# A change to a kernel

A Trainium2 kernel in Tile. Each change is traced through the code before it is run; then its result is given, and at the end why.

## The inputs

From the reference program:

~~~python
kernel_name = 'mk_decoder_postln_d4_seqx_r4_3a42c5'
~~~

The reference program's inputs, by name, type and shape:

~~~text
x: float32 [2, 1024, 256]
ctx_768: float32 [2, 154, 192]
mask_BxS2_bk0: bool [2, 154]
L0_attn_keys: float32 [4, 512, 256]
L0_attn_values: float32 [4, 512, 256]
L0_attn_attn_mask: bool [4, 512]
L0_attn_mu_r: float32 [256]
L0_attn_mu_k: float32 [256]
L0_attn_mu_v: float32 [256]
L0_attn_mu_g: float32 [256]
L0_attn_mu_a: float32 [256]
L0_attn_mu_d: float32 [256]
L0_attn_dA: float32 [256, 64]
L0_attn_dB: float32 [64, 256]
L0_attn_db: float32 [256]
L0_attn_aA: float32 [256, 64]
L0_attn_aB: float32 [64, 256]
L0_attn_ab: float32 [256]
L0_attn_gA: float32 [256, 64]
L0_attn_gB: float32 [64, 256]
L0_attn_rW1: float32 [256, 307]
L0_attn_rb1: float32 [307]
L0_attn_rW2: float32 [307, 256]
L0_attn_rb2: float32 [256]
L0_attn_kW1: float32 [256, 307]
L0_attn_kb1: float32 [307]
L0_attn_kW2: float32 [307, 256]
L0_attn_kb2: float32 [256]
L0_attn_vW1: float32 [256, 307]
L0_attn_vb1: float32 [307]
L0_attn_vW2: float32 [307, 256]
L0_attn_vb2: float32 [256]
L0_attn_oW1: float32 [256, 307]
L0_attn_ob1: float32 [307]
L0_attn_oW2: float32 [307, 256]
L0_attn_ob2: float32 [256]
L0_attn_rem_mult: float32 [256]
L0_attn_iclr_mix: float32 [256]
L0_attn_bonus_mult: float32 [256]
L0_attn_ln_g: float32 [256]
L0_attn_ln_b: float32 [256]
L0_xattn_wq: float32 [256, 256]
L0_xattn_bq: float32 [256]
L0_xattn_wk: float32 [192, 256]
L0_xattn_bk: float32 [256]
L0_xattn_wv: float32 [192, 256]
L0_xattn_bv: float32 [256]
L0_xattn_wo: float32 [256, 256]
L0_xattn_bo: float32 [256]
L0_ffn_rms_weight: float32 [256]
L0_ffn_gate_w: float32 [8, 256]
L0_ffn_w1: float32 [8, 896, 256]
L0_ffn_w2: float32 [8, 256, 896]
L0_ffn_w3: float32 [8, 896, 256]
L1_attn_Wq: float32 [256, 256]
L1_attn_Wkv: float32 [256, 512]
L1_attn_q_g: float32 [16]
L1_attn_q_b: float32 [16]
L1_attn_k_g: float32 [16]
L1_attn_k_b: float32 [16]
L1_attn_Wwin: float32 [256, 32]
L1_attn_bwin: float32 [32]
L1_attn_Wout: float32 [256, 256]
L1_xattn_Wq: float32 [256, 256]
L1_xattn_bq: float32 [256]
L1_xattn_Wk: float32 [192, 256]
L1_xattn_bk: float32 [256]
L1_xattn_Wv: float32 [192, 256]
L1_xattn_bv: float32 [256]
L1_xattn_Wo: float32 [256, 256]
L1_xattn_bo: float32 [256]
L1_ffn_w1: float32 [1024, 256]
L1_ffn_b1: float32 [1024]
L1_ffn_w2: float32 [256, 1024]
L1_ffn_b2: float32 [256]
L2_attn_q_w: float32 [256, 256]
L2_attn_kv_w: float32 [32, 256]
L2_attn_proj_w: float32 [256, 256]
L2_attn_proj_b: float32 [256]
L2_xattn_Wq: float32 [256, 256]
L2_xattn_bq: float32 [256]
L2_xattn_Wk: float32 [192, 256]
L2_xattn_bk: float32 [256]
L2_xattn_Wv: float32 [192, 256]
L2_xattn_bv: float32 [256]
L2_ffn_rW1: float32 [256, 1024]
L2_ffn_rb1: float32 [1024]
L2_ffn_rW2: float32 [1024, 1024]
L2_ffn_rb2: float32 [1024]
L2_ffn_rW3: float32 [1024, 8]
L2_ffn_rb3: float32 [8]
L2_ffn_eW1: float32 [8, 256, 1024]
L2_ffn_eb1: float32 [8, 1024]
L2_ffn_eW2: float32 [8, 1024, 256]
L2_ffn_eb2: float32 [8, 256]
L3_attn_Wq: float32 [256, 256]
L3_attn_Wkv: float32 [128, 256]
L3_attn_Wproj: float32 [256, 256]
L3_xattn_ln_x_g: float32 [192]
L3_xattn_ln_x_b: float32 [192]
L3_xattn_ln_l_g: float32 [256]
L3_xattn_ln_l_b: float32 [256]
L3_xattn_qn_g: float32 [64]
L3_xattn_kn_g: float32 [64]
L3_xattn_Wq: float32 [256, 256]
L3_xattn_Wkv: float32 [512, 192]
L3_xattn_Wlkv: float32 [512, 256]
L3_xattn_Wo: float32 [256, 256]
L3_xattn_bo: float32 [256]
L3_ffn_W1: float32 [1024, 256]
L3_ffn_b1: float32 [1024]
L3_ffn_W2: float32 [256, 1024]
L3_ffn_b2: float32 [256]
~~~

## The kernel

This version passes the check below. Parts that the changes do not touch are left out, as marked.

~~~python
from contextlib import ExitStack
import numpy as np
import concourse.bass as bass
import concourse.tile as tile
from concourse import mybir
from concourse._compat import with_exitstack
F = mybir.dt.float32
BF = mybir.dt.bfloat16
U8 = mybir.dt.uint8
AF = mybir.ActivationFunctionType
ALU = mybir.AluOpType
AX = mybir.AxisListType
B, S, D = 2, 1024, 256
T = B * S
NT = T // 128
TPB = S // 128
SK, DC = 154, 192
KH = SK // 2
H, HD = 16, 16
E0 = 307
NE = 8
CAP = 160
CH = CAP // 2
ROUND = 12582912.0
SLOT = 5376
# ... lines 26 to 40 left out
def _rows():
    v = [("L0_attn_ob2", D)]
    for l in ("L0", "L1"):
        v += [(f"{l}_xattn_bv", D), (f"{l}_xattn_bo", D)]
    v += [("L1_attn_q_g", HD), ("L1_attn_k_g", HD), ("L1_attn_q_b", HD), ("L1_attn_k_b", HD), ("L1_attn_bwin", 32)]
    v += [("L1_ffn_b1", 1024), ("L1_ffn_b2", D), ("L2_attn_proj_b", D), ("L2_xattn_bv", D)]
    v += [("L2_ffn_rb3", NE), ("L2_ffn_eb2", NE * D), ("L3_xattn_bo", D), ("L3_ffn_b2", D)]
    return v
def _offsets(items, width):
    off, n = {}, 0
    for name, length in items:
        off[name] = n
        n += width(length)
    return off, n
COLS, NCOL = _offsets(_columns(), lambda n: -(-n // 128))
ROWS, NROW = _offsets(_rows(), lambda n: n)
_CONST = [("ident", 128), ("heads", 128), ("ones", 128), ("strict", 128), ("own", 128), ("prev", 128),
          ("sel", 32), ("hmask", 8), ("desc", 8), ("slots", CAP), ("rel", 17), ("eps", 2),
          ("cos", TPB * HD), ("sin", TPB * HD)]
CST, NCST = _offsets(_CONST, lambda n: n)
# ... lines 61 to 63 left out
    one = np.ones((128, 128), bool)
# ... lines 65 to 79 left out
def _layout(inputs):
    g = {k: np.asarray(v) for k, v in inputs.items()}
    g["L3_xattn_qn_g"] = np.tile(g["L3_xattn_qn_g"], 2)
    g["L3_xattn_kn_g"] = np.tile(g["L3_xattn_kn_g"], 2)
# ... lines 84 to 116 left out
    a["L2a_k"] = np.tile(g["L2_attn_kv_w"][:HD], (8, 1)).T
# ... lines 118 to 129 left out
class Decoder:
    def __init__(self, ctx, tc, ins, out):
        self.tc, self.nc, self.ins, self.out = tc, tc.nc, ins, out
        nc = tc.nc
        self.per = ctx.enter_context(tc.tile_pool(name="persist", bufs=1))
        self.wp = ctx.enter_context(tc.tile_pool(name="weights", bufs=2))
        self.sp = ctx.enter_context(tc.tile_pool(name="small", bufs=4))
        PS = bass.MemoryType.PSUM
        self.psa = ctx.enter_context(tc.tile_pool(name="psa", bufs=4, space=PS))
        self.pst = ctx.enter_context(tc.tile_pool(name="pst", bufs=2, space=PS))
        self.pso = ctx.enter_context(tc.tile_pool(name="pso", bufs=2, space=PS))
        per = self.per
        self.cst = per.tile([128, NCST], F, name="cst")
        nc.sync.dma_start(self.cst, ins["consts"])
        self.x = per.tile([128, NT, D], F, name="x")
        for g in range(4):
            nc.sync.dma_start(self.x[:, 4 * g:4 * g + 4],
                              ins["x"][512 * g:512 * (g + 1)].rearrange("(n p) d -> p n d", p=128))
        self.cols = per.tile([128, NCOL], F, name="cols")
        nc.sync.dma_start(self.cols, ins["cols"])
        self.xT = per.tile([128, 2, T], F, name="xT")
        self.ctxT = per.tile([96, 2, B * SK], F, name="ctxT")
        nc.sync.dma_start(self.ctxT, ins["ctxT"].rearrange("(c p) n -> p c n", p=96))
        self.st = per.tile([128, NT, 6], F, name="st")
        self.mv = per.tile([128, NT, 2], F, name="mv")
        self.ident = self.k("ident")
        self.ones_row = self.k("ones")[0:1, :]
        self.flip = 0
    def k(self, name):
        w = dict(_CONST)[name]
        return self.cst[:, CST[name]:CST[name] + w]
    def col(self, name, c=0, p=128):
        o = COLS[name] + c
        return self.cols[:p, o:o + 1]
    def pa(self):
        return self.psa.tile([128, 512], F, name="pa")
    def pt(self):
        return self.pst.tile([128, 512], F, name="pt")
    def po(self):
        return self.pso.tile([128, 512], F, name="po")
    def copy(self, dst, src):
        self.flip ^= 1
        if self.flip:
            self.nc.scalar.copy(dst, src)
        else:
            self.nc.vector.tensor_copy(dst, src)
    def mm(self, out, pairs):
        n = len(pairs)
        for i, (l, r) in enumerate(pairs):
            self.nc.tensor.matmul(out, l, r, start=(i == 0), stop=(i == n - 1))
    def row_pair(self, row, m=128):
        return (self.ones_row[:, :m], row)
    def slot(self):
        return [self.wp.tile([128, SLOT], F, name="w"), 0]
    def load(self, slot, src, p=128):
        K, N = src.shape
        full, rest = divmod(K, p)
        c = full + (1 if rest else 0)
        t, o = slot
        v = t[:, o:o + c * N].rearrange("q (c n) -> q c n", c=c)
        slot[1] = o + c * N
        assert slot[1] <= SLOT
        self.nc.sync.dma_start(v[:p, :full], src[:full * p].rearrange("(c q) n -> q c n", q=p))
        if rest:
            self.nc.sync.dma_start(v[:rest, full], src[full * p:])
        return v
    def rows(self, slot, name, n):
        t, o = slot
        slot[1] = o + n
        assert slot[1] <= SLOT
        self.nc.sync.dma_start(t[0:1, o:o + n], self.ins["rows"][:, ROWS[name]:ROWS[name] + n])
        return t[0:1, o:o + n]
    def rows_all(self, slot, name, n):
        t, o = slot
        slot[1] = o + n
        assert slot[1] <= SLOT
        self.nc.sync.dma_start(t[:, o:o + n],
                               self.ins["rows"][0:1, ROWS[name]:ROWS[name] + n].to_broadcast([128, n]))
        return t[:, o:o + n]
    def transpose_pair(self, src):
        ps = self.pt()
        for c in range(2):
            self.nc.tensor.transpose(ps[:, c * 128:(c + 1) * 128], src[:, c * 128:(c + 1) * 128], self.ident)
        return ps[:, 0:256].rearrange("p (c t) -> p c t", c=2)
    def make_xT(self):
        for i in range(NT):
            self.copy(self.xT[:, :, i * 128:(i + 1) * 128], self.transpose_pair(self.x[:, i]))
    def xt(self, c, i):
        return self.xT[:, c, i * 128:(i + 1) * 128]
    def features(self, dst, w, func, bias, src=None, kp=128, n=T, step=512):
        src = self.xT if src is None else src
        for t0 in range(0, n, step):
            t1 = min(n, t0 + step)
            for m in range(2):
                ps = self.pa()
                self.mm(ps[:, :t1 - t0], [(w[:kp, c, m * 128:(m + 1) * 128], src[:kp, c, t0:t1]) for c in range(2)])
                if bias is None:
                    self.copy(dst[:, m, t0:t1], ps[:, :t1 - t0])
                else:
                    self.nc.scalar.activation(dst[:, m, t0:t1], ps[:, :t1 - t0], func, bias=self.col(bias, m))
    def residual(self, i, ps):
        self.nc.vector.tensor_tensor(self.x[:, i], self.x[:, i], ps, ALU.add)
        self.stats(i)
    def stats(self, i):
        self.nc.vector.bn_stats(self.st[:, i], self.x[:, i])
        self.nc.vector.bn_aggr(self.mv[:, i], self.st[:, i])
    def rstd(self, dst, var, eps):
        self.nc.scalar.activation(dst, var, AF.Sqrt, bias=eps)
        self.nc.vector.reciprocal(dst, dst)
    @property
    def eps5(self):
        return self.k("eps")[:, 0:1]
    @property
    def eps6(self):
        return self.k("eps")[:, 1:2]
    def post_norm(self):
        nc = self.nc
        r = self.sp.tile([128, NT], F, name="rs")
        self.rstd(r, self.mv[:, :, 1], self.eps5)
        for i in range(NT):
            nc.vector.tensor_scalar(self.x[:, i], self.x[:, i], self.mv[:, i, 0:1], r[:, i:i + 1], ALU.subtract, ALU.mult)
# ... lines 251 to 267 left out
    EC = ((0, 128), (128, 128), (256, E0 - 256))
    def hidden(self, h, w1, b1, src, n):
        for m, (o, e) in enumerate(self.EC):
            ps = self.pa()
            self.mm(ps[:e, :n], [(w1[:, c, o:o + e], src[:, c]) for c in range(2)])
            self.nc.scalar.activation(h[:e, m], ps[:e, :n], AF.Gelu, bias=self.col(b1, m, e))
    def l0_attn(self, w, after_loads):
        nc, tc = self.nc, self.tc
        self.make_xT()
        with ExitStack() as cx:
            dram = cx.enter_context(tc.tile_pool(name="l0dram", bufs=1, space=bass.MemoryType.DRAM))
            scr = {n: dram.tile([B, D, S], F, name="s_" + n) for n in ("b", "d", "n", "v", "k", "r", "bonus")}
            with tc.tile_pool(name="l0a", bufs=2) as p:
                for blk in range(4):
                    b, t0 = divmod(blk * 512, S)
                    self.l0_inputs(w, p, scr, b, t0)
            after_loads()
            self.l0_scan(w, scr, cx)
    def mixed(self, dst, mu, src):
        for c in range(2):
            self.nc.vector.tensor_scalar(dst[:, c], src[:, c], self.col(mu, c), None, ALU.add)
    def l0_inputs(self, w, p, scr, b, t0):
        nc = self.nc
        N = 512
        src = self.xT[:, :, b * S + t0:b * S + t0 + N]
        big = lambda name, bufs=1: p.tile([128, 2, N], F, name=name, bufs=bufs)
        v3 = {}
        for m in "kvr":
            xm = big("xm", 2)
            self.mixed(xm, "L0_attn_mu_" + m, src)
            h = p.tile([128, 3, N], F, name="h", bufs=2)
# ... lines 299 to 306 left out
        for m in "ad":
# ... lines 308 to 311 left out
            low[m] = p.tile([64, N], F, name="low", bufs=2)
# ... lines 313 to 323 left out
        nc.scalar.activation(dec, dec, AF.Exp, scale=-0.7408182206817179)
# ... lines 325 to 349 left out
    def l0_scan(self, w, scr, cx):
        nc, tc = self.nc, self.tc
        p = cx.enter_context(tc.tile_pool(name="l0s", bufs=2))
        TB, HB = 64, 32
        wide = {n: scr[n].rearrange("b (h j) t -> (b h) j t", h=H) for n in "bdnv"}
        quart = {n: scr[n].rearrange("b (h q j) t -> (b h) q j t", h=H, q=4) for n in "kr"}
        S0 = p.tile([128, 4, HD], F, name="S0")
        nc.vector.memset(S0, 0.0)
        prev = S0
        po = None
        for t0 in range(0, S, TB):
            raw = {}
            for n in "bdnv":
                raw[n] = p.tile([128, HD, TB], F, name="raw_" + n, bufs=1)
                for q in range(4):
                    nc.sync.dma_start(raw[n][32 * q:32 * q + 32], wide[n][:, :, t0:t0 + TB])
            for n in "kr":
                raw[n] = p.tile([128, 4, TB], F, name="raw_" + n)
# ... lines 368 to 370 left out
            for n in "bdn":
                seq[n] = p.tile([128, TB, HD], F, name="seq_" + n)
                nc.scalar.copy(seq[n], raw[n].rearrange("p j t -> p t j"))
            if t0 % 128 == 0:
                po = p.tile([128, 128, HD], F, name="poT")
            for u0 in range(0, TB, HB):
                hb = p.tile([128, HB, 4, HD], F, name="hb")
# ... lines 378 to 381 left out
                for u in range(HB):
                    at = lambda n: seq[n][:, u0 + u].unsqueeze(1).to_broadcast([128, 4, HD])
                    m = p.tile([128, 4, HD], F, name="m")
                    nc.vector.tensor_tensor(m, prev, at("b"), ALU.mult)
                    y = p.tile([128, 4, HD], F, name="y")
                    nc.vector.tensor_tensor(y, prev, at("d"), ALU.mult)
                    tau = p.tile([128, 4], F, name="tau")
                    nc.vector.tensor_reduce(tau, m, AX.X, ALU.add)
                    nc.vector.tensor_tensor(y, y, hb[:, u], ALU.add)
                    z = p.tile([128, 4, HD], F, name="z")
# ... lines 392 to 394 left out
                S0 = p.tile([128, 4, HD], F, name="S0")
# ... lines 396 to 399 left out
                g2 = p.tile([128, HB, 2, HD], F, name="g2", bufs=1)
# ... lines 401 to 405 left out
    def l0_output(self, w, p, scr, po, s):
        nc = self.nc
        bon = p.tile([128, B, 2, 128], F, name="bonus", bufs=1)
        for b in range(B):
            nc.gpsimd.dma_start(bon[:, b], scr["bonus"][b, :, s * 128:(s + 1) * 128].rearrange("(c q) t -> q c t", q=128))
        ps = self.pa()
# ... lines 412 to 418 left out
        y = p.tile([128, B, D], F, name="yo", bufs=1)
        nc.scalar.copy(y.rearrange("p b (h j) -> p (b h) j", j=HD), ps.rearrange("p (j m) -> p m j", j=HD))
        nc.vector.tensor_tensor(y, y, pb.rearrange("p (b d) -> p b d", b=B), ALU.add)
        st = p.tile([128, B, 6], F, name="yst", bufs=1)
        mv = p.tile([128, B, 2], F, name="ymv", bufs=1)
        rs = p.tile([128, B], F, name="yrs", bufs=1)
# ... lines 425 to 430 left out
        z = p.tile([128, 2, B, 128], F, name="zo", bufs=1)
        xm = p.tile([128, 2, B, 128], F, name="xg", bufs=1)
# ... lines 433 to 445 left out
        low = p.tile([64, 256], F, name="glow", bufs=1)
# ... lines 447 to 450 left out
        gate = p.tile([128, 2, B, 128], F, name="xg", bufs=1)
        nc.scalar.activation(gate.rearrange("p c b t -> p (c b t)"), pg, AF.Sigmoid)
        nc.gpsimd.tensor_tensor(z, z, gate, ALU.mult)
        h = p.tile([128, 3, 256], F, name="ho", bufs=1)
# ... lines 455 to 460 left out
    def load_xattn(self, pre, layer):
        s = self.slot()
        w = {m: self.load(s, self.ins[f"{pre}_w{m}"], 96 if m in "kv" else 128) for m in "qkvo"}
        w["bv"] = self.rows(s, f"{layer}_xattn_bv", D)
        w["bo"] = self.rows(s, f"{layer}_xattn_bo", D)
        return w
    def load_l0_xattn(self):
        return self.load_xattn("L0x", "L0")
    def load_l1_xattn(self):
        return self.load_xattn("L1x", "L1")
    def l0_xattn(self, w, after_loads):
        self.xattn(w, after_loads, "L0", None)
    def l1_xattn(self, w, after_loads):
        self.xattn(w, after_loads, "L1", 40000.0)
    def masked_heads(self, dst, src, n):
        sh = [128, 8, n]
        self.nc.gpsimd.tensor_tensor(dst, src.unsqueeze(1).to_broadcast(sh),
                                     self.k("hmask").unsqueeze(2).to_broadcast(sh), ALU.mult)
    def xattn(self, w, after_loads, layer, clip):
# ... lines 480 to 482 left out
        with ExitStack() as cx:
            p1 = cx.enter_context(tc.tile_pool(name="xa1", bufs=1))
            p = cx.enter_context(tc.tile_pool(name="xa", bufs=2))
            kT = p1.tile([128, 2, B * SK], F, name="kT")
            self.features(kT, w["k"], AF.Identity, f"{layer}_xattn_bk", self.ctxT, 96, B * SK)
            kx = p1.tile([128, B, 2, 8, SK], F, name="kx")
            v = p1.tile([KH, B, 2, H, HD + 1], F, name="v")
# ... lines 490 to 498 left out
            qT = p1.tile([128, 2, T], F, name="qT")
            self.features(qT, w["q"], AF.Identity, f"{layer}_xattn_bq")
            for i in range(NT):
                b = i // TPB
                e = p.tile([128, H, SK], F, name="e")
                mx = p.tile([128, H], F, name="mx")
# ... lines 505 to 517 left out
                eT = p.tile([KH, H, 2, 128], F, name="eT")
# ... lines 519 to 528 left out
    def normalise(self, p, av, heads=H, hd=HD):
        nc = self.nc
        a3 = av[:, :heads * (hd + 1)].rearrange("p (h d) -> p h d", h=heads)
        rs = p.tile([128, heads], F, name="rsum")
        nc.vector.reciprocal(rs, a3[:, :, hd])
        o = p.tile([128, heads * hd], F, name="o")
        nc.vector.tensor_tensor(o.rearrange("p (h d) -> p h d", h=heads), a3[:, :, 0:hd],
                                rs.unsqueeze(2).to_broadcast([128, heads, hd]), ALU.mult)
        return o
    def attend_out(self, p, i, av, wo, bo, heads=H, hd=HD):
        oT = p.tile([128, 2, 128], F, name="oT")
        self.copy(oT, self.transpose_pair(self.normalise(p, av, heads, hd)))
        ps = self.po()
        self.mm(ps[:, :D], [(oT[:, c], wo[:, c]) for c in range(2)] + ([self.row_pair(bo)] if bo is not None else []))
        self.residual(i, ps[:, :D])
    def top2(self, p, lg):
# ... lines 545 to 548 left out
        s = p.tile(sh, F, name="t2s")
        t = p.tile(sh, F, name="t2t")
        r = p.tile([128, NT], F, name="t2r")
# ... lines 552 to 558 left out
        for k in range(2):
            m = p.tile([128, NT], F, name=f"t2m{k}")
            oh = p.tile(sh, F, name=f"t2h{k}")
# ... lines 562 to 571 left out
    def weigh(self, p, m1, m2, h1, h2):
        nc = self.nc
        sh = [128, NT, NE]
        cw = p.tile(sh, F, name="cw")
        t = p.tile(sh, F, name="t2t")
        nc.vector.tensor_tensor(cw, h1, m1.unsqueeze(2).to_broadcast(sh), ALU.mult)
        nc.vector.tensor_tensor(t, h2, m2.unsqueeze(2).to_broadcast(sh), ALU.mult)
        nc.vector.tensor_tensor(cw, cw, t, ALU.add)
        return cw
    def mean_square(self, p, i, dst):
        junk = p.tile([128, D], F, name="junk")
        self.nc.scalar.activation(junk, self.x[:, i], AF.Square, scale=1.0 / 16.0, accum_out=dst[:, i:i + 1])
    IF = 896
    def load_expert0(self, e):
        s = self.slot()
        return [self.load(s, self.ins[f"L0f_{m}"][e]) for m in ("w1", "w3", "w2")]
    def load_l0_ffn(self):
        s = self.slot()
        return {"gate": self.load(s, self.ins["L0f_gate"])}
    def l0_ffn(self, w, after_loads):
        nc, tc = self.nc, self.tc
        ex = self.load_expert0(0)
        with ExitStack() as cx:
            p1 = cx.enter_context(tc.tile_pool(name="f01", bufs=1))
            p = cx.enter_context(tc.tile_pool(name="f0", bufs=2))
            ms = p1.tile([128, NT], F, name="ms")
# ... lines 598 to 600 left out
            lg = p1.tile([128, NT, NE], F, name="lg")
            hT = self.xT
            for i in range(NT):
                hx = p.tile([128, D], F, name="hx")
# ... lines 605 to 613 left out
            tot = p1.tile([128, NT], F, name="tot")
# ... lines 615 to 619 left out
            NC = self.IF // 128
            for e in range(NE):
# ... lines 622 to 626 left out
                for g in range(4):
                    cols = slice(g * 512, (g + 1) * 512)
                    hid = p.tile([128, NC, 512], F, name="hid")
                    for m in range(NC):
# ... lines 631 to 634 left out
                        a = p.tile([128, 512], F, name="a")
# ... lines 636 to 645 left out
    def load_l1_attn(self):
        s = self.slot()
        w = {m: self.load(s, self.ins[f"L1a_{m}"]) for m in ("Wq", "Wkv", "Wwin", "Wout")}
        w["bwin"] = self.rows(s, "L1_attn_bwin", 32)
        w["gain"] = self.rows_all(s, "L1_attn_q_g", 32)
        w["bias"] = self.rows_all(s, "L1_attn_q_b", 32)
        return w
    def l1_attn(self, w, after_loads):
# ... lines 654 to 656 left out
        W = 17
        PADS = S + W - 1
        with ExitStack() as cx:
            dram = cx.enter_context(tc.tile_pool(name="w1dram", bufs=1, space=bass.MemoryType.DRAM))
            p1 = cx.enter_context(tc.tile_pool(name="w1a", bufs=1))
            kd = [dram.tile([PADS, D], F, name=f"kd{b}") for b in range(B)]
            vd = [dram.tile([PADS, D], F, name=f"vd{b}") for b in range(B)]
            q = p1.tile([128, NT, D], F, name="q")
            pen = p1.tile([128, NT, W, H], F, name="pen")
            with tc.tile_pool(name="w1b", bufs=2) as p, tc.tile_pool(name="w1c", bufs=1) as pb:
                zero = pb.tile([8, D], F, name="zero")
# ... lines 668 to 672 left out
                kk = pb.tile([128, NT, D], F, name="kk")
                mean = pb.tile([128, NT, 2, H], F, name="mean")
                var = pb.tile([128, NT, 2, H], F, name="var")
                wp = pb.tile([128, NT, 2, H], F, name="wp")
                heads = lambda a: a.rearrange("p (h d) -> p h d", h=H)
                for i in range(NT):
                    b, r = divmod(i, TPB)
                    for n, dst, cols in (("Wq", q[:, i], 0), ("Wkv", kk[:, i], 0), ("Wkv", None, D), ("Wwin", None, 0)):
# ... lines 681 to 686 left out
                        if dst is None:
                            vt = p.tile([128, D], F, name="vt")
# ... lines 689 to 692 left out
                    for a, src in enumerate((q[:, i], kk[:, i])):
# ... lines 694 to 697 left out
                        sq = p.tile([128, D], F, name="sq")
# ... lines 699 to 719 left out
            with tc.tile_pool(name="w1d", bufs=2) as p:
                sh = [128, W, H]
                for i in range(NT):
                    b, r = divmod(i, TPB)
                    win = {}
                    for n, t in (("k", kd[b]), ("v", vd[b])):
                        win[n] = p.tile([128, W, H, HD], F, name="win_" + n, bufs=2 if n == "k" else 1)
# ... lines 727 to 730 left out
                    s = p.tile([128, W, H], F, name="s")
# ... lines 732 to 735 left out
                    mx = p.tile([128, H], F, name="mx")
# ... lines 737 to 746 left out
                    o = p.tile([128, D], F, name="o")
                    nc.vector.tensor_reduce(o, win["v"].rearrange("p w h d -> p (h d) w"), AX.X, ALU.add)
                    self.copy(self.xT[:, :, i * 128:(i + 1) * 128], self.transpose_pair(o))
                for i in range(NT):
                    ps = self.po()
                    self.mm(ps[:, :D], [(self.xt(c, i), w["Wout"][:, c]) for c in range(2)])
                    o = p.tile([128, D], F, name="o")
                    nc.scalar.activation(o, ps[:, :D], AF.Silu)
                    self.residual(i, o)
    def ternary(self, p, dst, w, count, additive):
        nc = self.nc
        g = p.tile([128, 1], F, name="tg", bufs=2)
        r = p.tile([128, 1], F, name="tr", bufs=2)
        nc.vector.tensor_reduce(r, w, AX.X, ALU.add, apply_absolute_value=True)
        ps = self.po()
# ... lines 762 to 768 left out
    def load_l1_ffn(self):
        s = self.slot()
        w = {m: self.load(s, self.ins[f"L1f_{m}"]) for m in ("w1", "w2")}
        w["raw1"] = s[0][:, 0:2048]
        w["raw2"] = s[0][:, 2048:4096]
        w["b1"] = self.rows_all(s, "L1_ffn_b1", 1024)
        w["b2"] = self.rows_all(s, "L1_ffn_b2", D)
        return w
    def quantise(self, p, dst, src, rs, top):
        nc = self.nc
        sc = p.tile([128, 1], F, name="qsc")
        nc.vector.tensor_scalar(top, top, rs, 1e-5, ALU.mult, ALU.max)
        nc.vector.reciprocal(sc, top)
        nc.vector.tensor_scalar(sc, sc, 127.0, None, ALU.mult)
        nc.vector.tensor_scalar(top, top, 1.0 / 127.0, None, ALU.mult)
        nc.vector.tensor_scalar(dst, src, rs, sc, ALU.mult, ALU.mult)
        nc.vector.tensor_scalar(dst, dst, 127.0, -128.0, ALU.min, ALU.max)
        nc.vector.tensor_scalar(dst, dst, ROUND, None, ALU.add)
        nc.vector.tensor_scalar(dst, dst, -ROUND, None, ALU.add)
    def l1_ffn(self, w, after_loads):
        nc, tc = self.nc, self.tc
        after_loads()
        HID = 1024
        with ExitStack() as cx:
            p1 = cx.enter_context(tc.tile_pool(name="b1p", bufs=1))
            p = cx.enter_context(tc.tile_pool(name="b2p", bufs=2))
            q1 = p1.tile([128, 2, HID], BF, name="q1")
            q2 = p1.tile([128, 8, D], BF, name="q2")
            g1 = self.ternary(p1, q1.rearrange("p c n -> p (c n)"), w["raw1"], D * HID, False)
            g2 = self.ternary(p1, q2.rearrange("p c n -> p (c n)"), w["raw2"], D * HID, False)
            ms = p1.tile([128, NT], F, name="ms")
            top = p1.tile([128, NT], F, name="top")
# ... lines 801 to 804 left out
            for g in range(4):
                hs = []
                hm = p.tile([128, 4], F, name="hm")
                ht = p.tile([128, 4], F, name="ht")
                for k in range(4):
                    i = g * 4 + k
                    xq = p.tile([128, D], F, name="xq")
                    self.quantise(p, xq, self.x[:, i], ms[:, i:i + 1], top[:, i:i + 1])
                    nc.vector.tensor_tensor(top[:, i:i + 1], top[:, i:i + 1], g1, ALU.mult)
                    xqT = p.tile([128, 2, 128], BF, name="xqT")
                    self.copy(xqT, self.transpose_pair(xq))
                    h = p.tile([128, HID], F, name=f"h{k}")
# ... lines 817 to 822 left out
                    junk = p.tile([128, HID], F, name="hjunk")
# ... lines 824 to 827 left out
                for k in range(4):
# ... lines 829 to 832 left out
                    hT = p.tile([128, 8, 128], BF, name="hT")
# ... lines 834 to 844 left out
    def load_l2_attn(self):
        s = self.slot()
        w = {m: self.load(s, self.ins[f"L2a_{m}"]) for m in "qkvo"}
        w["bo"] = self.rows(s, "L2_attn_proj_b", D)
        return w
    def l2_attn(self, w, after_loads):
# ... lines 851 to 853 left out
        W = 64
        with ExitStack() as cx:
            p1 = cx.enter_context(tc.tile_pool(name="la1", bufs=1))
            p = cx.enter_context(tc.tile_pool(name="la", bufs=2))
            v = p1.tile([128, T // W, 2, HD + 1], F, name="v")
# ... lines 859 to 868 left out
            kT = p1.tile([128, T], F, name="kT")
# ... lines 870 to 873 left out
            qT = p1.tile([128, 2, T], F, name="qT")
            self.features(qT, w["q"], None, None)
            for i in range(NT):
                kx = p.tile([128, 8, 128], F, name="kx")
                self.masked_heads(kx, kT[:, i * 128:(i + 1) * 128], 128)
                eT = p.tile([128, 8, 128], F, name="eT")
                for c in range(2):
# ... lines 881 to 885 left out
                    mx = p.tile([128, 8], F, name="mx")
                    nc.vector.tensor_reduce(mx, s3, AX.X, ALU.max)
                    e = p.tile([128, 8, W], F, name="e")
# ... lines 889 to 900 left out
    def load_l2_xattn(self):
        s = self.slot()
        w = {m: self.load(s, self.ins[f"L2x_w{m}"], 128 if m == "q" else 96) for m in "qkv"}
        w["bv"] = self.rows(s, "L2_xattn_bv", D)
        return w
    def l2_xattn(self, w, after_loads):
# ... lines 907 to 909 left out
        with ExitStack() as cx:
            p1 = cx.enter_context(tc.tile_pool(name="lx1", bufs=1))
            p = cx.enter_context(tc.tile_pool(name="lx", bufs=2))
            kT = p1.tile([128, 2, B * SK], F, name="kT")
            self.features(kT, w["k"], AF.Identity, "L2_xattn_bk", self.ctxT, 96, B * SK)
            v = p1.tile([KH, B, 2, D], F, name="v")
# ... lines 916 to 922 left out
            qT = p1.tile([128, 2, T], F, name="qT")
            self.features(qT, w["q"], AF.Identity, "L2_xattn_bq")
            for i in range(NT):
# ... lines 926 to 928 left out
                mx = p.tile([128, 1], F, name="mx")
                rs = p.tile([128, 1], F, name="rs1")
                nc.vector.tensor_reduce(mx, ps[:, :SK], AX.X, ALU.max)
                nc.vector.tensor_scalar(mx, mx, -1.0 / 16.0, None, ALU.mult)
                e = p.tile([128, SK], F, name="e")
# ... lines 934 to 938 left out
                eT = p.tile([KH, 2, 128], F, name="eT")
# ... lines 940 to 944 left out
    def load_l2_ffn(self):
        i = self.ins
        s = self.slot()
        w = {"rW1": self.load(s, i["L2f_rW1"]), "rW3": self.load(s, i["L2f_rW3"])}
        a = self.load(s, i["L2f_rW2"][:384])
        w["rb3"] = self.rows(s, "L2_ffn_rb3", NE)
        s = self.slot()
        b = self.load(s, i["L2f_rW2"][384:])
        w["rW2"] = [a[:, k] for k in range(3)] + [b[:, k] for k in range(5)]
        return w
    def load_expert2(self, e):
        s = self.slot()
        w = [self.load(s, self.ins[f"L2f_{m}"][e]) for m in ("eW1", "eW2")]
        t, o = s
        self.nc.sync.dma_start(t[0:1, o:o + D], self.ins["rows"][:, ROWS["L2_ffn_eb2"] + e * D:ROWS["L2_ffn_eb2"] + (e + 1) * D])
        return w + [t[0:1, o:o + D]]
    def l2_ffn(self, w, after_loads):
        nc, tc = self.nc, self.tc
        self.make_xT()
        HID, MC = 1024, 8
        sh = [128, NT, NE]
        with ExitStack() as cx:
            p1 = cx.enter_context(tc.tile_pool(name="m1", bufs=1))
            lg = p1.tile(sh, F, name="lg")
            with tc.tile_pool(name="m2", bufs=1) as p:
                for g in range(4):
                    cols = slice(g * 512, (g + 1) * 512)
                    ha = p.tile([128, MC, 512], F, name="ha")
                    hb = p.tile([128, MC, 512], F, name="hb")
# ... lines 974 to 989 left out
            cnt = p1.tile(sh, F, name="cnt")
            nc.vector.tensor_tensor(cnt, h1, h2, ALU.add)
            flat = lambda a: a.rearrange("p n e -> p (n e)")
            tot = p1.tile(sh, F, name="tot")
            place = p1.tile(sh, F, name="place")
# ... lines 995 to 997 left out
            before = p1.tile(sh, F, name="before")
# ... lines 999 to 1010 left out
            xd = p1.tile([128, NE, 2, B, CAP], F, name="xd")
            with tc.tile_pool(name="m3", bufs=1) as p:
                for b in range(B):
                    hot = p.tile([128, TPB, NE, CAP], F, name="hot")
# ... lines 1015 to 1022 left out
            p = cx.enter_context(tc.tile_pool(name="m4", bufs=2))
            eo = p1.tile([CH, NE, B * 2, D], F, name="eo")
            NS = B * CAP
            for e in range(NE):
# ... lines 1027 to 1031 left out
                h = p.tile([128, MC, NS], F, name="h")
# ... lines 1033 to 1040 left out
            for i in range(NT):
                b = i // TPB
                hot = p.tile([128, NE, CAP], F, name="hotw")
                nc.vector.tensor_tensor(hot, slots, place[:, i].unsqueeze(2).to_broadcast(s4), ALU.is_equal)
                nc.gpsimd.tensor_tensor(hot, hot, cw[:, i].unsqueeze(2).to_broadcast(s4), ALU.mult)
                hotT = p.tile([CH, NE * 2, 128], F, name="hotT")
# ... lines 1047 to 1055 left out
    def load_l3_attn(self):
        s = self.slot()
        return {m: self.load(s, self.ins[f"L3a_{m}"]) for m in ("Wq", "Wkv", "Wproj")}
    def l3_attn(self, w, after_loads):
# ... lines 1060 to 1062 left out
        NH = 20
        with ExitStack() as cx:
            p1 = cx.enter_context(tc.tile_pool(name="r1", bufs=1))
            p = cx.enter_context(tc.tile_pool(name="r2", bufs=2))
            qT = p1.tile([128, 2, T], F, name="qT")
            kT = p1.tile([128, 2, T], F, name="kT")
            v = p1.tile([128, NT, 4, HD + 1], F, name="v")
            nc.gpsimd.memset(v, 1.0)
            table = lambda n, r: self.k(n)[:, r * HD:(r + 1) * HD].unsqueeze(1)
            for i in range(NT):
# ... lines 1073 to 1076 left out
                qk = p.tile([128, NH, HD], F, name="qk")
                nc.scalar.copy(qk.rearrange("p h d -> p (h d)"), ps[:, :NH * HD])
                nc.scalar.copy(v[:, i, :, 0:HD], ps[:, NH * HD:NH * HD + 64].rearrange("p (h d) -> p h d", h=4))
                t = p.tile([128, NH, HD], F, name="t")
                n = p.tile([128, NH], F, name="n")
# ... lines 1082 to 1093 left out
                kr = p.tile([128, 4, 4, HD], F, name="kr")
# ... lines 1095 to 1099 left out
            for i in range(NT):
                r = i % TPB
                kx = p.tile([128, 2, 8, 128], F, name="kx", bufs=3)
# ... lines 1103 to 1106 left out
                for h0 in range(0, H, 4):
                    es = []
                    for t, j, m in src:
# ... lines 1110 to 1113 left out
                        e = p.tile([128, 4, 128], F, name="e", bufs=4)
# ... lines 1115 to 1121 left out
    def load_l3_xattn(self):
        s = self.slot()
        w = {m: self.load(s, self.ins[f"L3x_{m}"], 96 if m == "Wkv" else 128) for m in ("Wq", "Wkv", "Wlkv", "Wo")}
        w["bo"] = self.rows(s, "L3_xattn_bo", D)
        return w
    def rms_heads(self, p, ps, rows):
        nc = self.nc
        o = p.tile([128, 4, 64], F, name="rh")
        n = p.tile([128, 4], F, name="rn")
        t = ps.rearrange("p (h d) -> p h d", h=4)
        nc.scalar.activation(o[:rows], t, AF.Square)
        nc.vector.tensor_reduce(n[:rows], o[:rows], AX.X, ALU.add)
        nc.vector.tensor_scalar(n[:rows], n[:rows], 1.0 / 64.0, 1e-16, ALU.mult, ALU.max)
        nc.scalar.activation(n[:rows], n[:rows], AF.Sqrt)
        nc.vector.reciprocal(n[:rows], n[:rows])
        nc.vector.tensor_tensor(o[:rows], t, n[:rows].unsqueeze(2).to_broadcast([rows, 4, 64]), ALU.mult)
        return o.rearrange("p h d -> p (h d)")
    def l3_xattn(self, w, after_loads):
        nc, tc = self.nc, self.tc
        after_loads()
        NH, HW = 4, 64
        NK = SK + S
        spans = [(0, SK), (SK, SK + 512), (SK + 512, NK)]
        with ExitStack() as cx:
            p1 = cx.enter_context(tc.tile_pool(name="x1", bufs=1))
            p = cx.enter_context(tc.tile_pool(name="x2", bufs=2))
            ctx = p1.tile([KH, 4, DC], F, name="ctx")
            nc.sync.dma_start(ctx, self.ins["ctx"].rearrange("(n p) d -> p n d", p=KH))
            lng = p1.tile([96, 4], F, name="lng")
            nc.sync.dma_start(lng, self.ins["L3x_lng"])
            st = p1.tile([KH, 4, 6], F, name="cst")
            mv = p1.tile([KH, 4, 2], F, name="cmv")
            rs = p1.tile([KH, 4], F, name="crs")
            for n in range(4):
                nc.vector.bn_stats(st[:, n], ctx[:, n])
                nc.vector.bn_aggr(mv[:, n], st[:, n])
            self.rstd(rs, mv[:, :, 1], self.eps5[:KH])
            cT = p1.tile([96, 2, B * SK], F, name="cT")
# ... lines 1160 to 1166 left out
            rl = p1.tile([128, NT], F, name="rl")
# ... lines 1168 to 1170 left out
            for i in range(NT):
                xn = p.tile([128, D], F, name="xn")
                nc.vector.tensor_scalar(xn, self.x[:, i], self.mv[:, i, 0:1], rl[:, i:i + 1], ALU.subtract, ALU.mult)
                ps = self.transpose_pair(xn)
                for c in range(2):
                    nc.vector.tensor_scalar(self.xt(c, i), ps[:, c], self.col("L3_xattn_ln_l_g", c),
                                            self.col("L3_xattn_ln_l_b", c), ALU.mult, ALU.add)
            mu = p1.tile([1, B * SK], U8, name="mu")
            nc.sync.dma_start(mu, self.ins["mask"])
            mrow = p1.tile([1, B * SK], F, name="mrow")
            nc.vector.tensor_copy(mrow, mu)
            nc.vector.tensor_scalar(mrow, mrow, 1e30, -1e30, ALU.mult, ALU.add)
            qT = p1.tile([128, 2, T], F, name="qT")
            for i in range(NT):
                ps = self.pa()
                self.mm(ps[:, :D], [(self.xt(c, i), w["Wq"][:, c]) for c in range(2)])
                qn = self.rms_heads(p, ps[:, :D], 128)
                nc.vector.tensor_scalar(qT[:, :, i * 128:(i + 1) * 128], self.transpose_pair(qn),
                                        self.col("L3_xattn_qn_g"), 0.125, ALU.mult, ALU.mult)
            for b in range(B):
                kT = p.tile([128, 2, NK], F, name="kT")
                v = p.tile([128, 10, NH, HW + 1], F, name="v")
                nc.gpsimd.memset(v, 1.0)
                for n in range(10):
                    if n < 2:
                        rows, k0 = KH, n * KH
                        o = b * SK + k0
                        pairs = [(cT[:, c, o:o + KH], w["Wkv"][:96, c]) for c in range(2)]
                    else:
                        rows, k0 = 128, SK + (n - 2) * 128
                        pairs = [(self.xt(c, b * TPB + n - 2), w["Wlkv"][:, c]) for c in range(2)]
                    ps = self.pa()
                    self.mm(ps[:rows], pairs)
                    nc.scalar.copy(v[:rows, n, :, 0:HW], ps[:rows, D:2 * D].rearrange("p (h d) -> p h d", h=NH))
                    kn = self.rms_heads(p, ps[:rows, :D], rows)
                    pt = self.pt()
                    for c in range(2):
                        nc.tensor.transpose(pt[:, c * 128:c * 128 + rows], kn[:rows, c * 128:(c + 1) * 128], self.ident[:rows, :rows])
                    nc.vector.tensor_scalar(kT[:, :, k0:k0 + rows], pt[:, 0:256].rearrange("p (c t) -> p c t", c=2)[:, :, :rows],
                                            self.col("L3_xattn_kn_g"), None, ALU.mult)
                for r in range(TPB):
                    i = b * TPB + r
                    av = self.po()
                    for h in range(NH):
                        c, half = divmod(h, 2)
                        hp = slice(half * HW, (half + 1) * HW)
                        m3 = p.tile([128, 3], F, name="m3")
                        mx = p.tile([128, 1], F, name="mx")
                        scores = []
                        for n, (k0, k1) in enumerate(spans):
                            ps = self.pa()
                            pairs = [(qT[hp, c, i * 128:(i + 1) * 128], kT[hp, c, k0:k1])]
                            if n == 0:
                                pairs.append(self.row_pair(mrow[:, b * SK:(b + 1) * SK]))
                            self.mm(ps[:, :k1 - k0], pairs)
                            nc.vector.tensor_reduce(m3[:, n:n + 1], ps[:, :k1 - k0], AX.X, ALU.max)
                            scores.append(ps)
                        nc.vector.tensor_reduce(mx, m3, AX.X, ALU.max, negate=True)
                        e = p.tile([128, NK], F, name="e")
                        for ps, (k0, k1) in zip(scores, spans):
                            nc.scalar.activation(e[:, k0:k1], ps[:, :k1 - k0], AF.Exp, bias=mx)
                        eT = p.tile([128, 10, 128], F, name="eT")
                        for g0, g1 in ((0, 2), (2, 6), (6, 10)):
                            rows = KH if g0 == 0 else 128
                            pt = self.pt()
                            for n in range(g0, g1):
                                k0 = n * KH if n < 2 else SK + (n - 2) * 128
                                nc.tensor.transpose(pt[:rows, (n - g0) * 128:(n - g0 + 1) * 128], e[:, k0:k0 + rows], self.ident)
                            self.copy(eT[:rows, g0:g1], pt[:rows, :(g1 - g0) * 128].rearrange("p (n t) -> p n t", n=g1 - g0))
                        self.mm(av[:, h * 65:(h + 1) * 65],
                                [(eT[:KH if n < 2 else 128, n], v[:KH if n < 2 else 128, n, h]) for n in range(10)])
                    self.attend_out(p, i, av, w["Wo"], w["bo"], NH, HW)
    def load_l3_ffn(self):
        s = self.slot()
        w = {m: self.load(s, self.ins[f"L3f_{m}"]) for m in ("W1", "W2")}
        w["raw1"] = s[0][:, 0:2048]
        w["raw2"] = s[0][:, 2048:4096]
        w["b2"] = self.rows(s, "L3_ffn_b2", D)
        return w
    def l3_ffn(self, w, after_loads):
# ... lines 1251 to 1253 left out
        with tc.tile_pool(name="t1", bufs=2) as p:
            self.ternary(p, w["raw1"], w["raw1"], 1024 * D, True)
            self.ternary(p, w["raw2"], w["raw2"], 1024 * D, True)
            for g in range(4):
                h = p.tile([128, 8, 512], F, name="h")
                for m in range(8):
                    ps = self.pa()
                    self.mm(ps, [(w["W1"][:, c, m * 128:(m + 1) * 128], self.xT[:, c, g * 512:(g + 1) * 512]) for c in range(2)])
                    nc.scalar.activation(h[:, m], ps, AF.Relu, bias=self.col("L3_ffn_b1", m))
                for k in range(4):
                    ps = self.po()
                    self.mm(ps[:, :D], [(h[:, m, k * 128:(k + 1) * 128], w["W2"][:, m]) for m in range(8)] + [self.row_pair(w["b2"])])
                    self.residual(g * 4 + k, ps[:, :D])
    LAYERS = ("l0_attn", "l0_xattn", "l0_ffn", "l1_attn", "l1_xattn", "l1_ffn",
              "l2_attn", "l2_xattn", "l2_ffn", "l3_attn", "l3_xattn", "l3_ffn")
    def run(self):
        loads = [getattr(self, "load_" + n) for n in self.LAYERS]
        w = loads[0]()
        for i, name in enumerate(self.LAYERS):
            nxt = []
            def after_loads(i=i, nxt=nxt):
                if i + 1 < len(loads):
                    nxt.append(loads[i + 1]())
            getattr(self, name)(w, after_loads)
            self.post_norm()
            w = nxt[0] if nxt else None
        for i in range(NT):
            self.nc.sync.dma_start(self.out[i * 128:(i + 1) * 128], self.x[:, i])
@with_exitstack
def tile_decoder(ctx: ExitStack, tc: tile.TileContext, ins: dict, out: bass.AP):
    ctx.enter_context(tc.nc.allow_non_contiguous_dma(reason="strided feature-major scratch"))
    Decoder(ctx, tc, ins, out).run()
def kernel(**inputs):
    import concourse.bacc as bacc
    from concourse.bass_utils import run_bass_kernel_spmd
    nc = bacc.Bacc("TRN2", target_bir_lowering=False, num_devices=1)
    arrays, ins = {}, {}
    for name, a in _layout(inputs).items():
        arrays[f"in_{name}_dram"] = a
        ins[name] = nc.dram_tensor(f"in_{name}_dram", a.shape, mybir.dt.from_np(a.dtype), kind="ExternalInput").ap()
    out = nc.dram_tensor("out_0_dram", (T, D), F, kind="ExternalOutput").ap()
# ... lines 1295 to 1299 left out
~~~

## The check

Each version is built for the chip and then run in the instruction-level simulator with its race detector on. The run must end, and the outputs must be finite and agree with the reference within bounds. A version can fail by a data race, a semaphore race, a deadlock, NaN or inf, wrong values, a read of memory that it has not written, or a refusal by the build. The simulator fills memory that was never written with NaN and refuses most reads of bytes that still belong to an earlier tile. Tile gives a tile its slot at its first write; tiles of one tag take their slots in the order in which the code first writes them, while other ready work may be reordered; a deadlock over slots is found when the kernel is built.

## Change 1, to the kernel above

~~~diff
--- before.py
+++ after.py
@@ -134,10 +134,8 @@
         self.per = ctx.enter_context(tc.tile_pool(name="persist", bufs=1))
         self.wp = ctx.enter_context(tc.tile_pool(name="weights", bufs=2))
         self.sp = ctx.enter_context(tc.tile_pool(name="small", bufs=4))
-        PS = bass.MemoryType.PSUM
-        self.psa = ctx.enter_context(tc.tile_pool(name="psa", bufs=4, space=PS))
-        self.pst = ctx.enter_context(tc.tile_pool(name="pst", bufs=2, space=PS))
-        self.pso = ctx.enter_context(tc.tile_pool(name="pso", bufs=2, space=PS))
+        self.psum_cx = None
+        self.psum(4, 2, 2)
         per = self.per
         self.cst = per.tile([128, NCST], F, name="cst")
         nc.sync.dma_start(self.cst, ins["consts"])
@@ -1139,9 +1137,9 @@
     def l3_xattn(self, w, after_loads):
         nc, tc = self.nc, self.tc
         after_loads()
+        self.psum(5, 2, 1)
         NH, HW = 4, 64
         NK = SK + S
-        spans = [(0, SK), (SK, SK + 512), (SK + 512, NK)]
         with ExitStack() as cx:
             p1 = cx.enter_context(tc.tile_pool(name="x1", bufs=1))
             p = cx.enter_context(tc.tile_pool(name="x2", bufs=2))
@@ -1149,6 +1147,8 @@
             nc.sync.dma_start(ctx, self.ins["ctx"].rearrange("(n p) d -> p n d", p=KH))
             lng = p1.tile([96, 4], F, name="lng")
             nc.sync.dma_start(lng, self.ins["L3x_lng"])
+            mu = p1.tile([1, B * SK], U8, name="mu")
+            nc.sync.dma_start(mu, self.ins["mask"])
             st = p1.tile([KH, 4, 6], F, name="cst")
             mv = p1.tile([KH, 4, 2], F, name="cmv")
             rs = p1.tile([KH, 4], F, name="crs")
@@ -1175,11 +1175,9 @@
                 for c in range(2):
                     nc.vector.tensor_scalar(self.xt(c, i), ps[:, c], self.col("L3_xattn_ln_l_g", c),
                                             self.col("L3_xattn_ln_l_b", c), ALU.mult, ALU.add)
-            mu = p1.tile([1, B * SK], U8, name="mu")
-            nc.sync.dma_start(mu, self.ins["mask"])
             mrow = p1.tile([1, B * SK], F, name="mrow")
-            nc.vector.tensor_copy(mrow, mu)
-            nc.vector.tensor_scalar(mrow, mrow, 1e30, -1e30, ALU.mult, ALU.add)
+            nc.gpsimd.tensor_copy(mrow, mu)
+            nc.gpsimd.tensor_scalar(mrow, mrow, 1e30, -1e30, ALU.mult, ALU.add)
             qT = p1.tile([128, 2, T], F, name="qT")
             for i in range(NT):
                 ps = self.pa()
@@ -1189,8 +1187,7 @@
                                         self.col("L3_xattn_qn_g"), 0.125, ALU.mult, ALU.mult)
             for b in range(B):
                 kT = p.tile([128, 2, NK], F, name="kT")
-                v = p.tile([128, 10, NH, HW + 1], F, name="v")
-                nc.gpsimd.memset(v, 1.0)
+                v = p.tile([128, 10, NH * HW], F, name="v")
                 for n in range(10):
                     if n < 2:
                         rows, k0 = KH, n * KH
@@ -1201,7 +1198,7 @@
                         pairs = [(self.xt(c, b * TPB + n - 2), w["Wlkv"][:, c]) for c in range(2)]
                     ps = self.pa()
                     self.mm(ps[:rows], pairs)
-                    nc.scalar.copy(v[:rows, n, :, 0:HW], ps[:rows, D:2 * D].rearrange("p (h d) -> p h d", h=NH))
+                    nc.scalar.copy(v[:rows, n], ps[:rows, D:2 * D])
                     kn = self.rms_heads(p, ps[:rows, :D], rows)
                     pt = self.pt()
                     for c in range(2):
@@ -1209,37 +1206,8 @@
                     nc.vector.tensor_scalar(kT[:, :, k0:k0 + rows], pt[:, 0:256].rearrange("p (c t) -> p c t", c=2)[:, :, :rows],
                                             self.col("L3_xattn_kn_g"), None, ALU.mult)
                 for r in range(TPB):
-                    i = b * TPB + r
-                    av = self.po()
-                    for h in range(NH):
-                        c, half = divmod(h, 2)
-                        hp = slice(half * HW, (half + 1) * HW)
-                        m3 = p.tile([128, 3], F, name="m3")
-                        mx = p.tile([128, 1], F, name="mx")
-                        scores = []
-                        for n, (k0, k1) in enumerate(spans):
-                            ps = self.pa()
-                            pairs = [(qT[hp, c, i * 128:(i + 1) * 128], kT[hp, c, k0:k1])]
-                            if n == 0:
-                                pairs.append(self.row_pair(mrow[:, b * SK:(b + 1) * SK]))
-                            self.mm(ps[:, :k1 - k0], pairs)
-                            nc.vector.tensor_reduce(m3[:, n:n + 1], ps[:, :k1 - k0], AX.X, ALU.max)
-                            scores.append(ps)
-                        nc.vector.tensor_reduce(mx, m3, AX.X, ALU.max, negate=True)
-                        e = p.tile([128, NK], F, name="e")
-                        for ps, (k0, k1) in zip(scores, spans):
-                            nc.scalar.activation(e[:, k0:k1], ps[:, :k1 - k0], AF.Exp, bias=mx)
-                        eT = p.tile([128, 10, 128], F, name="eT")
-                        for g0, g1 in ((0, 2), (2, 6), (6, 10)):
-                            rows = KH if g0 == 0 else 128
-                            pt = self.pt()
-                            for n in range(g0, g1):
-                                k0 = n * KH if n < 2 else SK + (n - 2) * 128
-                                nc.tensor.transpose(pt[:rows, (n - g0) * 128:(n - g0 + 1) * 128], e[:, k0:k0 + rows], self.ident)
-                            self.copy(eT[:rows, g0:g1], pt[:rows, :(g1 - g0) * 128].rearrange("p (n t) -> p n t", n=g1 - g0))
-                        self.mm(av[:, h * 65:(h + 1) * 65],
-                                [(eT[:KH if n < 2 else 128, n], v[:KH if n < 2 else 128, n, h]) for n in range(10)])
-                    self.attend_out(p, i, av, w["Wo"], w["bo"], NH, HW)
+                    self.l3_xattn_tile(p, b * TPB + r, b, qT, kT, v, mrow, w)
+        self.psum(4, 2, 2)
     def load_l3_ffn(self):
         s = self.slot()
         w = {m: self.load(s, self.ins[f"L3f_{m}"]) for m in ("W1", "W2")}
@@ -1264,6 +1232,79 @@
                     ps = self.po()
                     self.mm(ps[:, :D], [(h[:, m, k * 128:(k + 1) * 128], w["W2"][:, m]) for m in range(8)] + [self.row_pair(w["b2"])])
                     self.residual(g * 4 + k, ps[:, :D])
+    def psum(self, a, t, o):
+        self.psum_close()
+        cx = self.psum_cx = ExitStack()
+        PS = bass.MemoryType.PSUM
+        self.psa, self.pst, self.pso = [cx.enter_context(self.tc.tile_pool(name=n, bufs=b, space=PS))
+                                        for n, b in (("psa", a), ("pst", t), ("pso", o))]
+    def psum_close(self):
+        if self.psum_cx is not None:
+            self.psum_cx.close()
+        self.psum_cx = None
+    def l3_xattn_tile(self, p, i, b, qT, kT, v, mrow, w):
+        nc = self.nc
+        HW, NK = 64, SK + S
+        tok = slice(i * 128, (i + 1) * 128)
+        half = [slice(0, HW), slice(HW, 128)]
+        oT = p.tile([128, 2, 128], F, name="oT")
+        for c in range(2):
+            wide = {}
+            for n in range(2):
+                for a in range(2):
+                    ps = wide[a, n] = self.pa()
+                    k0 = SK + n * 512
+                    nc.tensor.matmul(ps, qT[half[a], c, tok], kT[half[a], c, k0:k0 + 512], start=True, stop=True)
+            pc = self.pa()
+            pc3 = pc[:, :2 * SK].rearrange("p (a k) -> p a k", a=2)
+            for a in range(2):
+                self.mm(pc3[:, a], [(qT[half[a], c, tok], kT[half[a], c, 0:SK]),
+                                    self.row_pair(mrow[:, b * SK:(b + 1) * SK])])
+            m6 = p.tile([128, 2, 3], F, name="m6")
+            mx = p.tile([128, 2], F, name="mx")
+            for n in range(2):
+                for a in range(2):
+                    nc.vector.tensor_reduce(m6[:, a, n:n + 1], wide[a, n], AX.X, ALU.max)
+            nc.vector.tensor_reduce(m6[:, :, 2], pc3, AX.X, ALU.max)
+            nc.vector.tensor_reduce(mx, m6, AX.X, ALU.max, negate=True)
+            e = p.tile([128, 2, NK], F, name="e")
+            s6 = p.tile([128, 2, 3], F, name="s6")
+            for n in range(2):
+                for a in range(2):
+                    k0 = SK + n * 512
+                    nc.scalar.activation(e[:, a, k0:k0 + 512], wide[a, n], AF.Exp, bias=mx[:, a:a + 1], accum_out=s6[:, a, n:n + 1])
+            for a in range(2):
+                nc.scalar.activation(e[:, a, 0:SK], pc3[:, a], AF.Exp, bias=mx[:, a:a + 1], accum_out=s6[:, a, 2:3])
+            rs = p.tile([128, 2], F, name="rs2")
+            nc.vector.tensor_reduce(rs, s6, AX.X, ALU.add)
+            nc.vector.reciprocal(rs, rs)
+            ri = p.tile([128, 2, HW], F, name="ri")
+            nc.gpsimd.tensor_copy(ri, rs.unsqueeze(2).to_broadcast([128, 2, HW]))
+            eT = p.tile([128, 20, 128], F, name="eT")
+            at = {}
+            jobs = [(n, a) for n in range(2) for a in range(2)] + [(n, a) for a in range(2) for n in range(2, 10)]
+            for g in range(5):
+                pt = self.pt()
+                rows = KH if g == 0 else 128
+                for s, (n, a) in enumerate(jobs[g * 4:g * 4 + 4]):
+                    k0 = n * KH if n < 2 else SK + (n - 2) * 128
+                    nc.tensor.transpose(pt[:rows, s * 128:(s + 1) * 128], e[:, a, k0:k0 + rows], self.ident)
+                    at[n, a] = eT[:rows, g * 4 + s]
+                self.copy(eT[:rows, g * 4:g * 4 + 4], pt[:rows].rearrange("p (n t) -> p n t", n=4))
+            av = self.po()
+            for n in range(10):
+                rows = KH if n < 2 else 128
+                for a in range(2):
+                    o = (2 * c + a) * HW
+                    nc.tensor.matmul(av[half[a], 0:128], v[:rows, n, o:o + HW], at[n, a], start=(n == 0), stop=(n == 9))
+            pr = self.pt()
+            nc.tensor.transpose(pr[:, 0:128], ri.rearrange("p a d -> p (a d)"), self.ident)
+            rT = p.tile([128, 128], F, name="rT")
+            nc.scalar.copy(rT, pr[:, 0:128])
+            nc.vector.tensor_tensor(oT[:, c], av[:, 0:128], rT, ALU.mult)
+        ps = self.po()
+        self.mm(ps[:, :D], [(oT[:, c], w["Wo"][:, c]) for c in range(2)] + [self.row_pair(w["bo"])])
+        self.residual(i, ps[:, :D])
     LAYERS = ("l0_attn", "l0_xattn", "l0_ffn", "l1_attn", "l1_xattn", "l1_ffn",
               "l2_attn", "l2_xattn", "l2_ffn", "l3_attn", "l3_xattn", "l3_ffn")
     def run(self):
@@ -1279,6 +1320,7 @@
             w = nxt[0] if nxt else None
         for i in range(NT):
             self.nc.sync.dma_start(self.out[i * 128:(i + 1) * 128], self.x[:, i])
+        self.psum_close()
 @with_exitstack
 def tile_decoder(ctx: ExitStack, tc: tile.TileContext, ins: dict, out: bass.AP):
     ctx.enter_context(tc.nc.allow_non_contiguous_dma(reason="strided feature-major scratch"))
~~~

### Trace

1. The hunks, in order.
- `__init__`: the three PSUM pools move into `self.psum(4, 2, 2)`, with their own `ExitStack`.
- `l3_xattn` head: `self.psum(5, 2, 1)` closes and reopens psa, pst and pso; `spans` goes.
- The DMA into `mu` moves earlier.
- `mrow` is built on GpSimd instead of VectorE.
- `v` becomes `[128, 10, 256]`, with no ones column and no memset; its copy becomes flat.
- The query loop body becomes `l3_xattn_tile`; `self.psum(4, 2, 2)` follows the `with` block.
- New methods `psum`, `psum_close`, `l3_xattn_tile`; new tags m6, s6, rs2, ri, rT; e, eT and mx are resized; pa, pt and po are used differently.
- `run` ends with `psum_close()`.

2. PSUM pools. Each tile is `[128, 512]` fp32, one bank. 4+2+2 = 8 and 5+2+1 = 8 banks. The call `self.psum(5, 2, 1)` stands before the SBUF pools x1 and x2 open, and `self.psum(4, 2, 2)` after they close, so the nesting is clean. `post_norm` uses no PSUM, so no PSUM tile lives across a switch. `psum_close()` in `run` comes before `ctx` closes the persistent pools.

3. Does the slot count deadlock? For one c, four `wide` tiles and `pc` are live together until the Exp reads: five pa tiles, five slots. The Exps need only `mx`, which needs those five tiles, so all are released. For c=1 the five new tiles take slots released by the c=0 Exps. With pso at one slot: `av` for c=0 is last read by `nc.vector.tensor_tensor(oT[:, c], av[:, 0:128], rT, ALU.mult)`, which needs `rT` from `pr`, a pt tile first written after groups g=0..4, each released by its copy into `eT`. Then `av` for c=1, then the `Wo` tile, released by `residual`. No release depends on an allocation that waits for that same slot. Lines 1160 to 1170 are left out; the printed prologue holds one PSUM tile of a tag at a time. No cycle shows.

4. `mu` and `mrow`. The DMA writes `mu` before `nc.gpsimd.tensor_copy(mrow, mu)`; both operands are SBUF, one partition, uint8 to fp32. Mask 1 gives 1·1e30 − 1e30 = 0 and mask 0 gives −1e30, as before. GpSimd touches no PSUM here.

5. `v` without the memset. `nc.scalar.copy(v[:rows, n], ps[:rows, D:2 * D])` writes 77 rows for n=0,1 and 128 rows for n=2..9, all 256 columns. The reader takes `v[:rows, n, o:o + HW]` with the same `rows`, o = 0, 64, 128, 192. Rows 77..127 of n=0,1 stay unwritten and unread. The memset carried only the ones column, whose sum now comes from `accum_out`.

6. SBUF, per partition, pool x2 at two buffers. e: 2·1178·4 = 9424 B, so 18848; eT: 20·128·4 = 10240 B, so 20480. Before they were 9424 and 10240 in total. Growth is about 19.7 KiB plus ri and rT at 2 KiB, less the tags o and rsum. Total: x 16384, xT 16384, cst about 4.9 KiB, ctxT 2464, weights 43008; x1 about 24 KiB; x2 kT 18848, v 20480, e, eT, and about 10 KiB of small tags. That is near 192 KiB against about 208 KiB; `cols` has left-out size. The margin looks larger than 5 KiB.

7. The `wide` matmuls. a=0 reads partitions 0..63, row tile 0; a=1 reads partitions 64..127, row tile 64. Keys k0 = 154 and 666, ending at 1178 = NK. Each `(a, n)` has its own `self.pa()`, so different row tiles write different banks. This is safe.

8. The `pc` matmuls. `pc3` is one tile, columns 0..153 for a=0 and 154..307 for a=1, all 128 partitions. TensorE issues, in order:
- M1: `qT[0:64]`, `kT[0:64, c, 0:SK]`, row tile at partition 0, start, columns 0..153.
- M2: `ones_row`, `mrow`, partition 0, K=1, accumulate, columns 0..153.
- M3: `qT[64:128]`, `kT[64:128]`, row tile at partition 64, start, columns 154..307.
- M4: ones row at partition 0, accumulate, columns 154..307.
Do the written-bits break? M3's start clears the bank's bits after group a=0 has ended; data stays and nothing adds to it again. M4 finds M3's bits set and adds. The values hold.

9. Do M1 to M4 collide in the bank? The Trainium skill, "PSUM — Partial Sum Buffer", states that different row tiles may not access one bank at the same time, that software has to synchronise them, and that two writes from different row tiles of one tiling mode into one bank and quadrant raise the collision error. Tile gives two TensorE instructions on one bank queue order only. M1 (64 rows at 0) and M3 (64 rows at 64) are two row tiles of one mode writing the same bank on all four quadrants, with only M2 between them, itself on rows from 0 and on columns disjoint from M3's. The passing code has, for half=1, a 64-row matmul at partition 64 followed by the ones row into one bank. That pair differs: the two have different tile sizes and accumulate on the same columns. It never placed row tile 0 and row tile 64 of the 64-row mode in one PSUM tile; each head took fresh `self.pa()` tiles. No printed line puts a wait between M1 or M2 and M3. The Trainium skill, "TensorE: Matmul & The Clock Gate", states that matmuls on distinct row groups run concurrently, starting a few nanoseconds apart; in-order start and end does not keep them from overlapping. This is an unordered bank conflict, met at i=0, c=0.

10. Softmax. `m6[:, a, 0:2]` comes from `wide`, `m6[:, :, 2]` from `pc3`; all six entries are written before the negated max. Six activations fill all of `e` and all six entries of `s6`. `rs` is the reciprocal of the sum, at least 1 because the maximum contributes exp(0). `ri` is an SBUF broadcast on GpSimd, legal.

11. Transposes. `jobs` has 4 + 16 = 20 entries. g=0 holds (0,0), (0,1), (1,0), (1,1), rows 77, k0 = 0 and 77. g=1 holds n=2..5 of a=0; g=4 holds n=6..9 of a=1, last k0 = 154+896 = 1050, ending at 1178. All four column blocks of each `pt` are written before the copy.

12. `av`. Two groups interleave in one bank, a=0 on partitions 0..63 and a=1 on 64..127. A start clears only the quadrants it writes, so the a=1 start leaves the bits of quadrants 0 and 1 set. These are column tiles, with operands at partition 0, and may share a bank. The output is features by tokens for head 2c+a; `rT` holds the matching reciprocal on the same partitions. The multiply has one PSUM input. `oT[:, c]` matches `w["Wo"][:, c]`.

13. Weighing. Slots, written bytes, shapes and arithmetic close, and space appears to fit. The one open fault is `pc`, written from row tiles 0 and 64 in one bank with nothing ordering them, on the first query tile. The doubt is that the passing code already mixes row positions in a bank through the mask row, and M2 stands between the two 64-row matmuls, so a pass remains quite possible. The forecast is a PSUM bank conflict reported as a data race.

Verdict before the run: it fails with a data race (chance of passing: 42 in 100).

### Result

The version failed with a data race.

~~~text
PsumBankConflict: PSUM bank conflict (core 0): PE WRITE(pa_30209) and the earlier PE WRITE(pa_30209) both use PSUM bank 0, partitions 0-31, and nothing orders them: the earlier instruction is PE instruction #9457 and engine PE is only synchronized with PE instructions through #9454. PSUM collision: two Tensor Engine matmuls from different row tiles (stationary operands at SBUF partitions 0 and 64, tiling mode 64x128) write the same PSUM bank quadrant (partitions 0-127 and 0-127) without ordering. The PE array runs different row tiles of one tiling mode concurrently; on trn2 this is NRT error 1004 (PSUM_COLLISION) at 4 or more fp32 columns per matmul and silently wrong sums at 1-2 columns.
Prior Instruction I-30210 :  PE Matmult out=[dt.float32@pa_30209_set:[[512, 128], [1, 154]]] in=[dt.float32@kT_30038_set:[[2356, 64], [1, 154]], dt.float32@qT_29797_set:[[4096, 64], [1, 128]]] start_tensor_calc=True stop_tensor_calc=False tile_size=(64, 128) tile_position=(0, 0) 
Current Instruction I-30212 :  PE Matmult out=[dt.float32@pa_30209_set+154:[[512, 128], [1, 154]]] in=[dt.float32@kT_30038_set+150784:[[2356, 64], [1, 154]], dt.float32@qT_29797_set+262144:[[4096, 64], [1, 128]]] start_tensor_calc=True stop_tensor_calc=False tile_size=(64, 128) tile_position=(64, 0) 
~~~

## Trying a fix

Step 9 found it: current I-30212 (row tile 64, columns from 154) is M3, prior I-30210 (row tile 0) is M1, both writing `pa_30209`, bank 0. Each `a` needs its own bank; psa's five slots are taken, so `a=1` borrows a `pt` tile.

~~~diff
--- before.py
+++ after.py
@@ -1256,8 +1256,7 @@
                     k0 = SK + n * 512
                     nc.tensor.matmul(ps, qT[half[a], c, tok], kT[half[a], c, k0:k0 + 512], start=True, stop=True)
-            pc = self.pa()
-            pc3 = pc[:, :2 * SK].rearrange("p (a k) -> p a k", a=2)
+            pc3 = [ps[:, :SK] for ps in (self.pa(), self.pt())]
             for a in range(2):
-                self.mm(pc3[:, a], [(qT[half[a], c, tok], kT[half[a], c, 0:SK]),
+                self.mm(pc3[a], [(qT[half[a], c, tok], kT[half[a], c, 0:SK]),
                                     self.row_pair(mrow[:, b * SK:(b + 1) * SK])])
             m6 = p.tile([128, 2, 3], F, name="m6")
@@ -1266,5 +1265,6 @@
                 for a in range(2):
                     nc.vector.tensor_reduce(m6[:, a, n:n + 1], wide[a, n], AX.X, ALU.max)
-            nc.vector.tensor_reduce(m6[:, :, 2], pc3, AX.X, ALU.max)
+            for a in range(2):
+                nc.vector.tensor_reduce(m6[:, a, 2:3], pc3[a], AX.X, ALU.max)
             nc.vector.tensor_reduce(mx, m6, AX.X, ALU.max, negate=True)
             e = p.tile([128, 2, NK], F, name="e")
@@ -1275,5 +1275,5 @@
                     nc.scalar.activation(e[:, a, k0:k0 + 512], wide[a, n], AF.Exp, bias=mx[:, a:a + 1], accum_out=s6[:, a, n:n + 1])
             for a in range(2):
-                nc.scalar.activation(e[:, a, 0:SK], pc3[:, a], AF.Exp, bias=mx[:, a:a + 1], accum_out=s6[:, a, 2:3])
+                nc.scalar.activation(e[:, a, 0:SK], pc3[a], AF.Exp, bias=mx[:, a:a + 1], accum_out=s6[:, a, 2:3])
             rs = p.tile([128, 2], F, name="rs2")
             nc.vector.tensor_reduce(rs, s6, AX.X, ALU.add)
~~~

Each live score bank now takes one 64-row tile position, followed at most by the mask row, as in the passing code. Banks stay at 5+2+1. The borrowed `pt` tile is released by its Exp, which needs no later `pt` tile, so no slot cycle appears. The remaining risk is a fault hidden behind the first, chiefly the interleaved `av` groups on partitions 0 to 63 and 64 to 127; a pass is likely. Chance of passing: 82 in 100.

The patched version passed the check.

The patched version passed, so the bank conflict is gone and the `av` groups named as the risk ran clean; it was not run on a chip. The patch cures the fault. It gives up the joint reduce of the `pc3` scores over both heads and holds one of two `pt` slots until the `a=1` Exp. "Each `a` needs its own bank" is too strong: a wait between M1 and M3 would also serve. Taking both `pc3` tiles from `self.pa()` under `self.psum(6, 1, 1)` may be another way; it was not run, and lines 1160 to 1170, which may use `pt`, are left out.

## Why change 1 failed

The Trainium skill, "PSUM — Partial Sum Buffer", gives the rule: different row tiles must not write one bank at the same time, and software has to order them. Before the change every 64-row score matmul of `l3_xattn` took a fresh `self.pa()`, shared at most with its mask row. For two such writes that overlap on a chip, that page gives error 1004 from 4 fp32 columns per matmul.

The trace in hindsight. Step 9 decided it. Step 6 has a slip: the growth of e and eT, 9424 + 10240 = 19664 B, is 19.2 KiB, not 19.7 KiB; nothing rests on it. The result settles the doubt in step 13: the detector does not count the mask-row matmul between the two as ordering them. The build went through, so the slot count of step 3, the space of step 6 and the GpSimd operands of step 4 were accepted. Step 3 rested partly on left-out lines, and step 6 on estimates with the size of `cols` unknown. The patched version keeps the interleaved `av` groups unchanged, which supports step 12 in the simulator.

To carry over. When a change packs the outputs of several matmuls into one PSUM tile, compare the start partitions of their operands: two matmuls of one tile size that read from different row tiles, here partitions 0 and 64, must not write the same 32-partition quadrant of one bank without a wait, even on disjoint columns.
